# A change to a kernel

A Trainium2 kernel in Tile. Each change is traced through the code before it is run; then its result is given, and at the end why.

## The inputs

From the reference program:

~~~python
kernel_name = 'mk_adj_resnorm_d4_adj_128_1f6218'
~~~

The reference program's inputs, by name, type and shape:

~~~text
x: float32 [64, 256, 128]
adj: float32 [64, 256, 256]
L0_gnn_W: float32 [256, 128]
L0_gnn_b: float32 [128]
L1_gnn_W_in: float32 [128, 128]
L1_gnn_b_in: float32 [128]
L1_gnn_W_out: float32 [128, 128]
L1_gnn_b_out: float32 [128]
L1_gnn_W_node: float32 [128, 128]
L1_gnn_b_node: float32 [128]
L1_gnn_W_upd: float32 [128, 384]
L1_gnn_b_upd: float32 [128]
L2_gnn_W0: float32 [128, 128]
L2_gnn_b0: float32 [128]
L2_gnn_W1: float32 [128, 128]
L2_gnn_b1: float32 [128]
L2_gnn_W2: float32 [128, 128]
L2_gnn_b2: float32 [128]
L3_gnn_W1: float32 [256, 128]
L3_gnn_b1: float32 [128]
L3_gnn_g1: float32 [128]
L3_gnn_be1: float32 [128]
L3_gnn_W2: float32 [256, 128]
L3_gnn_b2: float32 [128]
L3_gnn_g2: float32 [128]
L3_gnn_be2: float32 [128]
~~~

## The kernel

This version passes the check below. Parts that the changes do not touch are left out, as marked.

~~~python
from contextlib import ExitStack
import concourse.bass as bass
import concourse.tile as tile
from concourse import mybir
from concourse.bass import ds
from concourse.masks import make_identity
from concourse._compat import with_exitstack
F32 = mybir.dt.float32
BF16 = mybir.dt.bfloat16
AF = mybir.ActivationFunctionType
ALU = mybir.AluOpType
F32R = mybir.dt.float32r
FP8 = mybir.dt.float8e4
I32 = mybir.dt.int32
AX = mybir.AxisListType
P = 128
EPS = 1e-5
LOWEST = -3.0e38
SLOTS = 40
RECTS = [(0, 14, 256), (14, 2, 202), (21, 3, 36), (16, 2, 142), (18, 2, 90), (20, 1, 48), (24, 16, 12)]
SLOT_AT, TILES, _o = {}, [], 0
for _s0, _n, _w in RECTS:
    for _s in range(_s0, _s0 + _n):
        SLOT_AT[_s] = (_o, _w)
        _o += _w
WIDTH = _o
TILE = 1024
TILES = [(t, min(TILE, WIDTH - t)) for t in range(0, WIDTH, TILE)]
SURE = [256, 250, 250, 246, 244, 240, 236, 232, 226, 216, 206, 190, 176, 150, 124, 98, 68, 38, 24, 10] + [0] * 20
BIG = 2.0 ** 100
UNROLL = 64
@with_exitstack
def kernel_body(
    ctx: ExitStack,
    tc: tile.TileContext,
    x, adj,
    l0_w, l0_b,
    l1_w_in, l1_b_in, l1_w_out, l1_b_out, l1_w_node, l1_b_node, l1_w_upd, l1_b_upd,
    l2_w0, l2_b0, l2_w1, l2_b1, l2_w2, l2_b2,
    l3_w1, l3_b1, l3_g1, l3_be1, l3_w2, l3_b2, l3_g2, l3_be2,
    out,
):
    nc = tc.nc
    B, N, D = x.shape
    assert N == 2 * P and D == P
    H = N // P
    consts = ctx.enter_context(tc.tile_pool(name="consts", bufs=1))
    ident = consts.tile([P, P], F32, name="ident")
    make_identity(nc, ident)
    half = consts.tile([P, N], F32, name="half")
    nc.vector.memset(half, 0.5)
    eps_t = consts.tile([P, 1], F32, name="eps_t")
    nc.vector.memset(eps_t, EPS)
    def load(src, shape, name):
        t = consts.tile(shape, F32, name=name)
        nc.sync.dma_start(t, src)
        return t
    def column(src, name):
        return load(bass.AP(tensor=src.tensor, offset=src.offset, ap=[[1, P], [1, 1]]), [P, 1], name)
    def spread(src, name):
        return load(bass.AP(tensor=src.tensor, offset=src.offset, ap=[[0, P], [1, P]]), [P, P], name)
    w0 = load(l0_w.rearrange("(c p) o -> p c o", p=P), [P, 2, P], "w0")
    w0qp = consts.tile([P, 2, P], F32, name="w0qp")
    nc.vector.tensor_copy(w0qp[:, 0], w0[:, 1])
    nc.vector.tensor_sub(w0qp[:, 1], w0[:, 0], w0[:, 1])
    b0 = column(l0_b, "b0")
    b0s = spread(l0_b, "b0s")
    w1_ioT = consts.tile([P, 2 * P], F32, name="w1_ioT")
    w1_nodeT = consts.tile([P, P], F32, name="w1_nodeT")
    w1_updT = consts.tile([P, 3, P], F32, name="w1_updT")
    b1_io = consts.tile([P, 2 * P], F32, name="b1_io")
    for c, src in enumerate((l1_b_in, l1_b_out)):
        nc.sync.dma_start(
            b1_io[:, c * P:(c + 1) * P],
            bass.AP(tensor=src.tensor, offset=src.offset, ap=[[0, P], [1, P]]),
        )
    b1_node = column(l1_b_node, "b1_node")
    b1_upd = spread(l1_b_upd, "b1_upd")
    w2 = [load(w, [P, P], f"w2_{i}") for i, w in enumerate((l2_w0, l2_w1, l2_w2))]
    b2 = [spread(b, f"b2_{i}") for i, b in enumerate((l2_b0, l2_b1, l2_b2))]
    w3c = consts.tile([P, 2, P], F32, name="w3c")
    b3c = consts.tile([P, 1], F32, name="b3c")
    g3 = column(l3_g1, "g3")
# ... lines 84 to 88 left out
    with tc.tile_pool(name="prep", bufs=1) as prep, tc.tile_pool(
        name="ps_prep", bufs=2, space=bass.MemoryType.PSUM
    ) as ps_prep:
        def transposed(dst, src, shape, name, part=lambda t: t):
            t = prep.tile(shape, F32, name=name)
            nc.sync.dma_start(t, src)
            for d, s in part(t) if dst is None else [(dst, t)]:
                pt = ps_prep.tile([P, P], F32, name="pt")
                nc.tensor.transpose(pt, s, ident)
                nc.vector.tensor_copy(d, pt)
# ... lines 99 to 101 left out
        transposed(
            None, l1_w_upd.rearrange("o (c k) -> o c k", k=P), [P, 3, P], "w1_upd",
            lambda t: [(w1_updT[:, c], t[:, c]) for c in range(3)],
        )
        w3 = prep.tile([P, 2, P], F32, name="w3")
        nc.sync.dma_start(w3, l3_w1.rearrange("(c p) o -> p c o", p=P))
        w3m = prep.tile([P, 2], F32, name="w3m")
        nc.vector.tensor_reduce(w3m, w3, AX.X, ALU.add)
        nc.vector.tensor_scalar(w3m, w3m, 1.0 / P, None, ALU.mult)
        for c in range(2):
            nc.vector.tensor_scalar(w3c[:, c], w3[:, c], w3m[:, c:c + 1], None, ALU.subtract)
        b3 = prep.tile([P, 1], F32, name="b3")
        nc.sync.dma_start(b3, bass.AP(tensor=l3_b1.tensor, offset=l3_b1.offset, ap=[[1, P], [1, 1]]))
        invp = prep.tile([P, P], F32, name="invp")
        nc.vector.memset(invp, 1.0 / P)
        pb = ps_prep.tile([P, P], F32, name="pt")
        nc.tensor.matmul(pb[:, :1], invp, b3, start=True, stop=True)
        nc.vector.tensor_sub(b3c, b3, pb[:, :1])
    class Shared:
        def __init__(self, work, state, ps_mm):
            self.work, self.state, self.ps_mm = work, state, ps_mm
        def psum(self):
            return self.ps_mm.tile([P, 512], F32, name="mm")
        def layernorm(self, dst, src, g=None, be=None):
            st = self.work.tile([P, H, 6], F32, name="st")
            mv = self.work.tile([P, H, 2], F32, name="mv")
# ... lines 128 to 131 left out
            rs = self.work.tile([P, H], F32, name="rs")
            nc.scalar.activation(rs, mv[:, :, 1], AF.Sqrt, bias=eps_t)
            yield
            nc.vector.reciprocal(rs, rs)
            for h in range(H):
                nc.vector.tensor_scalar(
                    dst[:, h], src[:, h], mv[:, h, 0:1], rs[:, h:h + 1], ALU.subtract, ALU.mult
                )
                if g is not None:
                    nc.vector.tensor_mul(dst[:, h], dst[:, h], g)
                    nc.vector.tensor_add(dst[:, h], dst[:, h], be)
        def elu(self, dst, t):
            m = self.work.tile([P, 512], F32, name="elu_m")
            f = t.free_size()
            m = m[:, :f]
            if len(t.shape) == 3:
                m = m.rearrange("p (h d) -> p h d", h=t.shape[1])
            nc.vector.tensor_scalar(m, t, 0.0, None, ALU.min)
            nc.scalar.activation(m, m, AF.Exp)
            nc.vector.tensor_scalar(t, t, 0.0, None, ALU.max)
            yield
            nc.vector.scalar_tensor_tensor(dst, m, -1.0, t, ALU.add, ALU.add)
        def to_features(self, xn, name):
            pt = self.psum()
            for h in range(H):
                nc.tensor.transpose(pt[:, h * P:(h + 1) * P], xn[:, h], ident)
            t = self.state.tile([P, N], F32, name=name)
            nc.scalar.copy(t, pt[:, :N])
            return t
        def node_tile(self, name):
            return self.state.tile([P, H, P], F32, name=name)
        def layers_1_2(self, s, an, aT, x1, deg_of):
# ... lines 164 to 166 left out
            io = work.tile([P, H, 2 * P], F32, name="io")
            pr = psum()
            for h in range(H):
                nc.tensor.matmul(pr[:, h * N:(h + 1) * N], xT[:, h * P:(h + 1) * P], w1_ioT, start=True, stop=True)
            yield
            for h in range(H):
                nc.vector.tensor_add(io[:, h], pr[:, h * N:(h + 1) * N], b1_io)
            yield from elu(io, io)
            yield
            pn = psum()
            nc.tensor.matmul(pn[:, :N], w1_nodeT, xT, start=True, stop=True)
            yield
            nd = work.tile([P, N], F32, name="nd")
            nc.vector.tensor_scalar(nd, pn[:, :N], b1_node, None, ALU.add)
            yield from elu(nd, nd)
            yield
            pg = psum()
# ... lines 184 to 188 left out
            ag = work.tile([P, 2, N], F32, name="ag")
            nc.scalar.copy(ag, pg.rearrange("p (c n) -> p c n", c=2))
            yield
            pu = psum()
            for h in range(H):
                cols = slice(h * P, (h + 1) * P)
                for c, part in enumerate((ag[:, 0], nd, ag[:, 1])):
                    nc.tensor.matmul(pu[:, cols], part[:, cols], w1_updT[:, c], start=c == 0, stop=c == 2)
            yield
            y = work.tile([P, H, P], F32, name="y")
# ... lines 199 to 201 left out
            yield
            nc.gpsimd.tensor_add(y, y, x1)
            x2 = self.node_tile("x2")
            yield from self.layernorm(x2, y)
            yield
            deg = work.tile([P, H], F32, name="deg")
            deg_of(deg)
            nc.vector.tensor_scalar(deg, deg, 1.0, None, ALU.add)
            pos = work.tile([P, H], F32, name="pos")
            nc.vector.tensor_scalar(pos, deg, 0.0, None, ALU.is_gt)
            nc.vector.tensor_scalar(deg, deg, 1e-30, None, ALU.max)
            dinv = work.tile([P, H], F32, name="dinv")
            nc.scalar.activation(dinv, deg, AF.Sqrt)
# ... lines 215 to 217 left out
            for h in range(H):
                blk = aT[:, h, h * P:(h + 1) * P]
                nc.gpsimd.tensor_add(blk, blk.bitcast(F32), ident)
            yield
            xT = self.to_features(x2, "xT")
            yield
            ph = psum()
            hs = work.tile([P, H, P], F32, name="hs")
            for h in range(H):
                nc.tensor.matmul(ph[:, h * P:(h + 1) * P], xT[:, h * P:(h + 1) * P], w2[0], start=True, stop=True)
            yield
            for h in range(H):
                nc.vector.tensor_add(hs[:, h], ph[:, h * P:(h + 1) * P], b2[0])
            yield from elu(hs, hs)
            yield from elu(hs, hs)
            yield
            for step in (1, 2):
                for h in range(H):
                    nc.vector.tensor_scalar(hs[:, h], hs[:, h], dinv[:, h:h + 1], None, ALU.mult)
                pa = psum()
                for h in range(H):
                    nc.tensor.matmul(pa[:, :N], hs[:, h], aT[:, h].bitcast(F32), start=h == 0, stop=h == H - 1)
                yield
                agg = work.tile([P, N], F32, name="agg")
                nc.scalar.copy(agg, pa[:, :N])
                yield
                po = psum()
                for h in range(H):
                    cols = slice(h * P, (h + 1) * P)
                    nc.tensor.matmul(po[:, cols], agg[:, cols], w2[step], start=True, stop=True)
                yield
                hs = work.tile([P, H, P], F32, name="hs")
# ... lines 250 to 253 left out
                if step == 1:
                    yield from elu(hs, hs)
                yield
            nc.gpsimd.tensor_add(hs, hs, x2)
            x3 = self.node_tile("x3")
            yield from self.layernorm(x3, hs)
            s["x3"] = x3
        def update(self, g, s, add_agg):
            x3 = s["x3"]
            pu = self.psum()
            for h in range(H):
                cols = slice(h * P, (h + 1) * P)
                nc.tensor.matmul(pu[:, cols], s["x3T"][:, cols], w3u[:, 0], start=True, stop=False)
                add_agg(pu[:, cols], h, False)
            yield
            y = self.work.tile([P, H, P], F32, name="y")
            for h in range(H):
                nc.vector.tensor_add(y[:, h], pu[:, h * P:(h + 1) * P], b3u)
            z = self.work.tile([P, H, P], F32, name="z")
            yield from self.layernorm(z, y, g3u, be3u)
            nc.vector.tensor_add(z, z, x3)
            o = self.work.tile([P, H, P], F32, name="o")
            yield from self.layernorm(o, z)
            nc.sync.dma_start(out[ds(g, 1)].rearrange("b (h p) d -> p (b h) d", p=P), o)
    def by_half(pt):
        return pt[:, :N].rearrange("p (h d) -> p h d", h=H)
    def together(*gens):
        gens = [[0, n, gen] for n, gen in gens]
        while gens:
            e = min(gens, key=lambda e: e[0] / e[1])
            e[0] += 1
            if next(e[2], gens) is gens:
                gens.remove(e)
    viol = consts.tile([P, 1 + 2 * H * H], F32, name="viol")
    nc.vector.memset(viol, 0.0)
    def sparse(ctx):
        cs = ctx.enter_context(tc.tile_pool(name="cs", bufs=1))
        ps_mm = ctx.enter_context(tc.tile_pool(name="ps_mm", bufs=2, space=bass.MemoryType.PSUM))
        ps_big = ctx.enter_context(tc.tile_pool(name="ps_big", bufs=2, space=bass.MemoryType.PSUM))
        ps_row = ctx.enter_context(tc.tile_pool(name="ps_row", bufs=1, space=bass.MemoryType.PSUM))
        ps_acc = ctx.enter_context(tc.tile_pool(name="ps_acc", bufs=1, space=bass.MemoryType.PSUM))
        ones = cs.tile([P, P], F32, name="ones")
        nc.vector.memset(ones, 1.0)
        ones_r = cs.tile([P, P], F32R, name="ones_r")
        nc.vector.tensor_copy(ones_r, ones)
        ones_b = cs.tile([P, 2], BF16, name="ones_b")
        nc.vector.memset(ones_b, 1.0)
        ident_r = cs.tile([P, P], F32R, name="ident_r")
        nc.vector.tensor_copy(ident_r, ident)
        upto_r = cs.tile([P, P], F32R, name="upto_r")
        iota_k = cs.tile([P, N], F32, name="iota_k")
        down = cs.tile([P, N], F32, name="down")
        slot1 = cs.tile([P, SLOTS], BF16, name="slot1")
        part = cs.tile([P, 1], F32, name="part")
        down_c = cs.tile([P, H, H], F32, name="down_c")
        cover = cs.tile([3, N], BF16, name="cover")
        most = cs.tile([P, H, H], F32, name="most")
        least = cs.tile([P, H, H], F32, name="least")
        ube = cs.tile([3, 2, P], BF16, name="ube")
        g_s0, g_n, g_w = RECTS[-1]
        pick = cs.tile([SLOTS, SLOTS], BF16, name="pick")
        low = cs.tile([SLOTS, P], BF16, name="low")
        nc.vector.memset(low, -BIG)
        tail = cs.tile([SLOTS, g_n, g_w], BF16, name="tail")
        with tc.tile_pool(name="cs_prep", bufs=1) as pp:
            t = pp.tile([P, P], F32, name="upto")
# ... lines 320 to 323 left out
            t = pp.tile([P, N], I32, name="iota_i")
            nc.gpsimd.iota(t, pattern=[[1, N]], base=0, channel_multiplier=0)
            nc.vector.tensor_copy(iota_k, t)
            t = pp.tile([P, 1], I32, name="part_i")
# ... lines 328 to 336 left out
            for t, slots in ((most, [w for s0, n, w in RECTS for _ in range(n)]), (least, SURE)):
                row = pp.tile([P, N], F32, name="slots")
# ... lines 339 to 344 left out
                for hk in range(H):
                    pt = ps_mm.tile([P, 512], F32, name="mm")
# ... lines 347 to 349 left out
            t = pp.tile([P, 1], F32, name="gbe")
            nc.scalar.activation(t, be3, AF.Gelu)
            t3 = pp.tile([P, 3], F32, name="gbe3")
            nc.vector.tensor_copy(t3, t.broadcast_to([P, 3]))
            pt = ps_mm.tile([P, 512], F32, name="mm")
            nc.tensor.matmul(pt[:3, :P], t3, w3u[:, 1], start=True, stop=True)
            rest = pp.tile([3, P], F32, name="u_rest")
            nc.vector.tensor_copy(rest, pt[:3, :P])
            total = pp.tile([3, P], F32, name="u_total")
            nc.vector.memset(total, 0.0)
            for i in range(3):
                t = pp.tile([3, P], BF16, name="u_part")
# ... lines 362 to 367 left out
            t = pp.tile([SLOTS, g_n, g_w], F32, name="tail_f")
# ... lines 369 to 374 left out
        state = ctx.enter_context(tc.tile_pool(name="state", bufs=2))
        hold = ctx.enter_context(tc.tile_pool(name="hold", bufs=3))
        pair = ctx.enter_context(tc.tile_pool(name="pair", bufs=1))
        work = ctx.enter_context(tc.tile_pool(name="work", bufs=1))
        big = ctx.enter_context(tc.tile_pool(name="big", bufs=2))
        sh = Shared(work, state, ps_mm)
        psum = sh.psum
        def pieces(lo, hi):
            for s0, n, w in RECTS:
                ss = [s for s in range(s0, s0 + n) if lo <= SLOT_AT[s][0] < hi]
                if ss:
                    assert SLOT_AT[ss[-1]][0] + w <= hi
                    yield ss[0], len(ss), w, SLOT_AT[ss[0]][0] - lo
        def block(ap, n, w, at):
            return ap[:, at:at + n * w].rearrange("p (s k) -> p s k", s=n)
        def widen(ap, n):
            return ap.unsqueeze(1).broadcast_to([ap.shape[0], n, ap.shape[1]])
        class Largest:
            def __init__(self):
                self.lanes = work.tile([P, 4, N], F32, name="lanes")
            def add(self, t, t0, tl):
                for s0, n, w, at in pieces(t0, t0 + tl):
# ... lines 397 to 401 left out
                    if n > 4:
                        p = work.tile([P, 1, w], F32, name="part_m")
# ... lines 404 to 407 left out
            def total(self):
                r = work.tile([P, N], F32, name="total_m")
                nc.vector.tensor_reduce(r, self.lanes.rearrange("p s k -> p k s"), AX.X, ALU.max)
                return r
        def split3(dst, src):
            r = work.tile([P, H, P], F32, name="rest")
            nc.scalar.copy(dst[:, 0], src)
            nc.vector.tensor_sub(r, src, dst[:, 0])
            nc.gpsimd.tensor_copy(dst[:, 1], r)
            nc.gpsimd.tensor_sub(dst[:, 2], r, dst[:, 1])
        def first(g, s):
            xn = sh.node_tile("x0")
            nc.sync.dma_start(xn, x[ds(g, 1)].rearrange("b (h p) d -> p (b h) d", p=P))
            an = pair.tile([P, H, N], F32, name="an")
            nc.sync.dma_start(an, adj[ds(g, 1)].rearrange("b (h p) j -> p (b h) j", p=P))
            nz = state.tile([P, H, N], F32R, name="nz")
            nc.vector.tensor_scalar(nz, an, 1.0, None, ALU.is_equal)
            nc.gpsimd.tensor_sub(an, an, nz.bitcast(F32))
            nzT = state.tile([P, H, N], F32R, name="nzT")
# ... lines 427 to 446 left out
            fl = work.tile([P, 1 + 2 * H * H], F32, name="fl")
            nc.vector.tensor_reduce(fl[:, 0:1], an, AX.XY, ALU.max, apply_absolute_value=True)
            dg = state.tile([P, H, H], F32, name="dg")
            nc.vector.tensor_copy(dg, pc[:, :2 * H * H].rearrange("p (a b t) -> p a b t", a=H, b=H)[:, :, :, 0])
            s["dg"] = dg
            kr = pair.tile([P, H, N], F32, name="kr")
# ... lines 453 to 455 left out
            kc = work.tile([P, H, H], F32, name="kc")
            nc.vector.scalar_tensor_tensor(kc, dg, float(N), down_c, ALU.mult, ALU.add)
            cmp = pair.tile([P, H, H, N], BF16, name="cmp")
            for hi in range(H):
                for h in range(H):
                    nc.vector.tensor_scalar(cmp[:, h, hi], kr[:, h], kc[:, hi, h:h + 1], None, ALU.is_lt)
            yield
            pp = psum()
# ... lines 464 to 471 left out
            pos = work.tile([P, H * H], F32, name="place")
            nc.vector.tensor_copy(pos, pp[:, :H * H])
            perm = state.tile([P, H, H, N], F32R, name="perm")
            for h in range(H):
                for hi in range(H):
                    c = h * H + hi
                    nc.vector.tensor_scalar(perm[:, h, hi], iota_k, pos[:, c:c + 1], None, ALU.is_equal)
            yield
            pz = psum()
# ... lines 481 to 486 left out
            nzp = pair.tile([P, H, N], F32R, name="nzp")
            nc.scalar.copy(nzp, pz.rearrange("p (h n) -> p h n", h=H))
            permT = hold.tile([P, H, H, N], F32R, name="permT")
            for h in range(H):
                pt = psum()
                for hk in range(H):
                    for hi in range(H):
# ... lines 494 to 496 left out
                        )
                nc.scalar.copy(permT[:, h].rearrange("p a n -> p (a n)"), pt)
            yield
            pr = psum()
            pg = psum()
            for h in range(H):
                nc.tensor.matmul(pr[:, h * N:(h + 1) * N], upto_r, nzp[:, h], start=True, stop=True)
            nc.tensor.matmul(pg, ones_r, nzp.rearrange("p h n -> p (h n)"), start=True, stop=True)
            rank = pair.tile([P, H, N], BF16, name="rank")
            nc.vector.tensor_mul(rank, pr.rearrange("p (h n) -> p h n", h=H), nzp.bitcast(F32))
            filled = hold.tile([3, H, N], BF16, name="filled")
            nc.scalar.copy(filled, pg[:3].rearrange("p (h n) -> p h n", h=H))
            pf = psum()
            for h in range(H):
                for hk in range(H):
                    c = (h * H + hk) * 2
                    nc.tensor.matmul(
                        pf[:, c:c + 2], nzp[:, h, hk * P:(hk + 1) * P], ones_r[:, :2], start=True, stop=True
                    )
            lack = pair.tile([SLOTS, H, N], BF16, name="lack")
            nc.vector.tensor_scalar(
                lack, pg[:SLOTS].rearrange("p (h n) -> p h n", h=H), part[:SLOTS], None, ALU.is_le
            )
            yield
# ... lines 521 to 526 left out
            lack_t = pair.tile([SLOTS, H, g_n, g_w], BF16, name="lack_t")
            for h in range(H):
                nc.vector.tensor_mul(lack_t[:, h], tail, widen(lack[:, h, :g_w], g_n))
            s.update(nz=nz, nzT=nzT, perm=perm, permT=permT, filled=filled)
            yield
            hot = hold.tile([P, H, WIDTH], FP8, name="hot")
            for h in range(H):
                for s0, n, w in RECTS:
                    nc.vector.tensor_tensor(
                        block(hot[:, h], n, w, SLOT_AT[s0][0]),
                        widen(rank[:, h, :w], n),
                        slot1[:, s0:s0 + n].unsqueeze(2).broadcast_to([P, n, w]),
                        ALU.is_equal,
                        saturate=False,
                    )
                    yield
            s["hot"] = hot
            pq = psum()
            for h in range(H):
                nc.tensor.matmul(
                    pq[:, h * N:(h + 1) * N], xT[:, h * P:(h + 1) * P], w0qp.rearrange("p c o -> p (c o)"),
                    start=True, stop=True,
                )
            pq = pq.rearrange("p (h c o) -> p h c o", h=H, c=2)
            q3 = work.tile([P, 3, H, P], BF16, name="q3")
            split3(q3, pq[:, :, 0])
            own = work.tile([P, H, P], F32, name="own")
# ... lines 554 to 556 left out
            mk = work.tile([P, H, H, P], F32, name="mk")
            for h in range(H):
                fold = Largest()
                for t0, tl in TILES:
                    pt = ps_big.tile([P, TILE], F32, name="bigp")
                    for b0_ in range(0, tl, 512):
                        bl = min(512, tl - b0_)
                        for i in range(3):
                            nc.tensor.matmul(
                                pt[:, b0_:b0_ + bl], q3[:, i, h], hot[:, h, t0 + b0_:t0 + b0_ + bl],
                                start=i == 0, stop=False,
                            )
                        last = None
                        todo = []
                        for s0, n, w, at in pieces(t0 + b0_, t0 + b0_ + bl):
                            if s0 >= g_s0:
                                todo.append((pt[:, b0_ + at:b0_ + at + n * w], low,
                                             lack_t[:, h].rearrange("p s k -> p (s k)")))
                                continue
                            for i in range(n):
                                m = SURE[s0 + i]
                                if m < w:
                                    c = b0_ + at + i * w
                                    todo.append((pt[:, c + m:c + w], pick[:, s0 + i:s0 + i + 1].broadcast_to([SLOTS, P]), lack[:, h, m:w]))
                        if not todo:
                            c = b0_
                            todo.append((pt[:, c:c + 2], pick[:, :1].broadcast_to([SLOTS, P]), lack[:, h, 0:2]))
                        for i, (o_, l_, r_) in enumerate(todo):
                            nc.tensor.matmul(o_, l_, r_, start=False, stop=i == len(todo) - 1)
                    fold.add(pt, t0, tl)
                    yield
                mx = fold.total()
                pt = psum()
                for hk in range(H):
                    nc.tensor.transpose(pt[:, hk * P:(hk + 1) * P], mx[:, hk * P:(hk + 1) * P], ident)
                nc.scalar.copy(mk[:, h], by_half(pt))
                yield
            pm = psum()
# ... lines 595 to 603 left out
            m0 = work.tile([P, H, P], F32, name="m0")
            nc.scalar.copy(m0, by_half(pm))
            nc.vector.tensor_max(m0, pm[:, N:].rearrange("p (h d) -> p h d", h=H), m0)
            nc.vector.tensor_add(m0, m0, own)
            y = work.tile([P, H, P], F32, name="y")
            nc.vector.scalar_tensor_tensor(y, m0, 0.0, xn, ALU.max, ALU.add)
            s["x1"] = sh.node_tile("x1")
            yield from sh.layernorm(s["x1"], y)
        def middle(g, s):
            dg = s["dg"]
            def deg_of(deg):
                nc.vector.tensor_add(deg, dg[:, :, 0], dg[:, :, 1])
            yield from sh.layers_1_2(s, s["nz"], s["nzT"], s["x1"], deg_of)
            yield
            x3, perm = s["x3"], s["perm"]
# ... lines 619 to 621 left out
            for h in range(H):
                nc.tensor.matmul(
                    pc[:, h * N:(h + 1) * N], x3T[:, h * P:(h + 1) * P], w3c.rearrange("p c o -> p (c o)"),
                    start=True, stop=True,
                )
            pcv = pc.rearrange("p (h c o) -> p h c o", h=H, c=2)
            c3 = state.tile([P, 3, H, P], BF16, name="c3")
            split3(c3, pcv[:, :, 0])
            dh = work.tile([P, H, P], F32R, name="dh")
            nc.scalar.copy(dh, pcv[:, :, 1])
            dl = work.tile([P, H, P], F32R, name="dl")
            nc.vector.tensor_sub(dl, pcv[:, :, 1], dh.bitcast(F32))
            pt = psum()
            nc.tensor.matmul(pt[:, :N], w3c[:, 0], x3T, start=True, stop=True)
            cT = work.tile([P, N], F32, name="cT")
            nc.scalar.copy(cT, pt[:, :N])
            yield
            pd = psum()
            for h in range(H):
                for i, (q, hi) in enumerate((q, hi) for q in (dh, dl) for hi in range(H)):
                    nc.tensor.matmul(
                        pd[:, h * N:(h + 1) * N], q[:, hi], perm[:, h, hi], start=i == 0, stop=i == 2 * H - 1
                    )
            yield
            pdv = pd.rearrange("p (h n) -> p h n", h=H)
            dT = work.tile([P, H, N], F32, name="dT")
            nc.scalar.activation(dT, pdv, AF.Identity, bias=b3c)
            dTh = state.tile([P, H, N], F32R, name="dTh")
            nc.scalar.copy(dTh, dT)
            dTl = state.tile([P, H, N], F32R, name="dTl")
            nc.gpsimd.tensor_sub(dTl, dT, dTh.bitcast(F32))
            c2 = work.tile([P, N], F32, name="c2")
            nc.gpsimd.tensor_mul(c2, cT, cT)
            d2 = work.tile([P, H, N], F32, name="d2")
            nc.gpsimd.tensor_mul(d2, dT, dT)
            yield
            pv = psum()
            for h in range(H):
                rows_h, cols = slice(h * P, (h + 1) * P), slice(h * N, (h + 1) * N)
                nc.tensor.matmul(pv[:, cols], cT[:, rows_h], dT[:, h], start=True, stop=False)
                nc.tensor.matmul(pv[:, cols], c2[:, rows_h], half, start=False, stop=False)
                nc.tensor.matmul(pv[:, cols], half[:, :P], d2[:, h], start=False, stop=True)
            yield
            rstd = state.tile([P, H, N], F32, name="rstd")
            nc.vector.tensor_scalar(
                rstd, pv.rearrange("p (h n) -> p h n", h=H), 2.0 / P, 0.0, ALU.mult, ALU.max
            )
            nc.scalar.activation(rstd, rstd, AF.Sqrt, bias=eps_t)
            yield
            nc.vector.reciprocal(rstd, rstd)
            s.update(x3T=x3T, c3=c3, dTh=dTh, dTl=dTl, rstd=rstd)
        def last(g, s):
            hot, rstd, c3, dTh, dTl = (s[k] for k in ("hot", "rstd", "c3", "dTh", "dTl"))
            acc = ps_acc.tile([P, H, N], F32, name="acc")
            def scales(h, t0, tl):
                v = big.tile([P, TILE], F32, name="v")
                for s0, n, w, at in pieces(t0, t0 + tl):
                    nc.gpsimd.tensor_mul(
                        block(v, n, w, at), block(hot[:, h, t0:], n, w, at), widen(rstd[:, h, :w], n)
                    )
                return v
            def messages(h, t0, tl, v):
                pt = ps_big.tile([P, TILE], F32, name="bigp")
                rs = big.tile([P, TILE], F32, name="rs_s")
                for b in range(0, tl, 512):
                    bl = min(512, tl - b)
                    pr = ps_row.tile([P, 512], F32, name="rowp")
                    nc.tensor.matmul(pr[:, :bl], ones, v[:, b:b + bl], start=True, stop=True)
                    nc.scalar.copy(rs[:, b:b + bl], pr[:, :bl])
                    for i in range(3):
                        nc.tensor.matmul(
                            pt[:, b:b + bl], c3[:, i, h], hot[:, h, t0 + b:t0 + b + bl], start=i == 0, stop=False
                        )
                    ps = list(pieces(t0 + b, t0 + b + bl))
                    for q in (dTh, dTl):
                        for i, (s0, n, w, at) in enumerate(ps):
                            nc.tensor.matmul(
                                block(pt[:, b:b + bl], n, w, at), ident_r, widen(q[:, h, :w], n),
                                start=False, stop=q is dTl and i == len(ps) - 1,
                            )
                msg = big.tile([P, TILE], F32, name="msg")
                nc.vector.tensor_mul(msg[:, :tl], pt[:, :tl], rs[:, :tl])
                nc.scalar.activation(msg[:, :tl], msg[:, :tl], AF.Gelu, bias=be3, scale=g3)
                return msg
            todo = [(h, t0, tl) for h in range(H) for t0, tl in TILES]
            v = scales(*todo[0])
            msgs = {}
            for i in range(len(todo) + 1):
                if i < len(todo):
                    v_next = scales(*todo[i + 1]) if i + 1 < len(todo) else None
                    yield
                    msgs[i] = messages(*todo[i], v)
                    v = v_next
                    yield
                if i == 0:
                    continue
                h, t0, tl = todo[i - 1]
                msg = msgs.pop(i - 1)
                for s0, n, w, at in pieces(t0, t0 + tl):
                    if n > 4:
                        p = work.tile([P, w], F32, name="part_s")
                        nc.vector.tensor_reduce(p, block(msg, n, w, at).rearrange("p s k -> p k s"), AX.X, ALU.add)
                        srcs = [p]
                    else:
                        srcs = [msg[:, at + k * w:at + (k + 1) * w] for k in range(n)]
                    for k, src in enumerate(srcs):
                        nc.tensor.matmul(acc[:, h, :w], w3u[:, 1], src, start=s0 == 0 and k == 0, stop=False)
                if t0 + tl == WIDTH:
                    nc.tensor.matmul(acc[:, h], ube[:, 1], cover, start=False, stop=False)
                    nc.tensor.matmul(acc[:, h], ube[:, 0], s["filled"][:, h], start=False, stop=True)
            yield
            accs = work.tile([P, H * N], F32, name="accs")
            nc.scalar.copy(accs, acc.rearrange("p h n -> p (h n)"))
            yield
            pt = psum()
            for c in range(0, H * N, P):
                nc.tensor.transpose(pt[:, c:c + P], accs[:, c:c + P], ident)
            ak = work.tile([P, H, H, P], F32, name="ak")
            nc.scalar.copy(ak.rearrange("p a b o -> p (a b o)"), pt)
            yield
            def add_agg(dst, hi, start):
                for j, (h, hk) in enumerate((h, hk) for h in range(H) for hk in range(H)):
                    nc.tensor.matmul(
                        dst, s["permT"][:, h, hk, hi * P:(hi + 1) * P].bitcast(F32), ak[:, h, hk],
                        start=start and j == 0, stop=j == H * H - 1,
                    )
            yield from sh.update(g, s, add_agg)
        U = next(u for u in (UNROLL, 8, 4, 2, 1) if B % u == 0)
        def steps(g0):
            ss = [{} for _ in range(U)]
            def stage(part, n, u):
                return [(n, part(g0 + u, ss[u]))] if u < U else []
            together(*stage(first, 38, 0))
            together(*stage(middle, 40, 0), *stage(first, 38, 1))
            for u in range(U):
                together(*stage(last, 28, u), *stage(middle, 40, u + 1), *stage(first, 38, u + 2))
        if U == B:
            steps(0)
        else:
            with tc.For_i(0, B, U) as g0:
                steps(g0)
    def general(ctx):
        U = next(u for u in (8, 4, 2, 1) if B % u == 0)
        CR = 16
        GR = 8
        cs = ctx.enter_context(tc.tile_pool(name="g_cs", bufs=1))
        state = ctx.enter_context(tc.tile_pool(name="g_state", bufs=3))
        work = ctx.enter_context(tc.tile_pool(name="g_work", bufs=2))
        flats = ctx.enter_context(tc.tile_pool(name="g_flats", bufs=2))
        rows = ctx.enter_context(tc.tile_pool(name="g_rows", bufs=4))
        ps_bc = ctx.enter_context(tc.tile_pool(name="g_ps_bc", bufs=5, space=bass.MemoryType.PSUM))
        ps_mm = ctx.enter_context(tc.tile_pool(name="g_ps_mm", bufs=3, space=bass.MemoryType.PSUM))
        sh = Shared(work, state, ps_mm)
        psum = sh.psum
        ones3 = cs.tile([3, P], BF16, name="ones3")
        def split3(dst, src):
            r = work.tile([P, H, N], F32, name="rest")
            nc.gpsimd.tensor_copy(dst[:, 0], src)
            nc.gpsimd.tensor_sub(r, src, dst[:, 0])
            nc.gpsimd.tensor_copy(dst[:, 1], r)
            nc.gpsimd.tensor_sub(r, r, dst[:, 1])
            nc.gpsimd.tensor_copy(dst[:, 2], r)
        def flat_chunk(src3, c, tag):
            h, r0 = divmod(c * CR, P)
            t = flats.tile([3, CR * N], BF16, name=tag)
            for s in range(3):
                nc.sync.dma_start(
                    t[s:s + 1].rearrange("o (r j) -> o r j", j=N),
                    src3[r0:r0 + CR, s, h],
                )
            return t
        def row_pair(flat, r):
            pt = ps_bc.tile([P, 2, N], F32, name="bc")
            nc.tensor.matmul(pt, ones3, flat[:, r * N:(r + 2) * N], start=True, stop=True)
            return pt
        def first(g, s):
            xn = sh.node_tile("x0")
            nc.sync.dma_start(xn, x[ds(g, 1)].rearrange("b (h p) d -> p (b h) d", p=P))
            an = state.tile([P, H, N], F32, name="an")
            nc.sync.dma_start(an, adj[ds(g, 1)].rearrange("b (h p) j -> p (b h) j", p=P))
            a3 = state.tile([P, 3, H, N], BF16, name="a3")
            split3(a3, an)
            s.update(an=an, a3=a3)
            xT = sh.to_features(xn, "xT")
            pq = psum()
            nc.tensor.matmul(pq[:, :N], w0qp[:, 1], xT, start=True, stop=True)
            nc.tensor.matmul(pq[:, N:], w0qp[:, 0], xT, start=True, stop=True)
            pT = work.tile([P, N], F32, name="pT")
            nc.vector.tensor_scalar(pT, pq[:, :N], b0, None, ALU.add)
            qT = work.tile([P, N], F32, name="qT")
            nc.vector.tensor_copy(qT, pq[:, N:])
            yield
            hT = work.tile([P, N], F32, name="hT")
            for c in range(N // CR):
                flat = flat_chunk(a3, c, "flat_0")
                for r in range(0, CR, 2):
                    a = row_pair(flat, r)
                    for k in range(2):
                        i = c * CR + r + k
                        t = rows.tile([P, N], F32, name="relu", bufs=16)
# ... lines 822 to 831 left out
            y = work.tile([P, H, P], F32, name="y")
            nc.vector.tensor_add(y, xn, by_half(pt))
            s["x1"] = sh.node_tile("x1")
            yield from sh.layernorm(s["x1"], y)
        def middle(g, s):
            an = s["an"]
            aT = state.tile([P, H, N], F32, name="aT")
            for hj in range(H):
                pt = psum()
                for hi in range(H):
                    nc.tensor.transpose(pt[:, hi * P:(hi + 1) * P], an[:, hi, hj * P:(hj + 1) * P], ident)
                nc.scalar.copy(aT[:, hj], pt[:, :N])
            yield
            def deg_of(deg):
                nc.vector.tensor_reduce(deg, an, AX.X, ALU.add)
            yield from sh.layers_1_2(s, an, aT, s["x1"], deg_of)
            yield
            x3T = sh.to_features(s["x3"], "x3T")
            yield
            pc = psum()
            nc.tensor.matmul(pc[:, :N], w3c[:, 0], x3T, start=True, stop=True)
            nc.tensor.matmul(pc[:, N:], w3c[:, 1], x3T, start=True, stop=True)
            yield
            cT = state.tile([P, N], F32, name="cT")
            nc.vector.tensor_copy(cT, pc[:, :N])
            dT = state.tile([P, N], F32, name="dT")
            nc.vector.tensor_scalar(dT, pc[:, N:], b3c, None, ALU.add)
            c2 = work.tile([P, N], F32, name="c2")
            nc.gpsimd.tensor_mul(c2, cT, cT)
            d2 = work.tile([P, N], F32, name="d2")
            nc.gpsimd.tensor_mul(d2, dT, dT)
            pv = psum()
            for h in range(H):
                rows_h, cols = slice(h * P, (h + 1) * P), slice(h * N, (h + 1) * N)
                nc.tensor.matmul(pv[:, cols], dT[:, rows_h], cT, start=True, stop=False)
                nc.tensor.matmul(pv[:, cols], half[:, :P], c2, start=False, stop=False)
                nc.tensor.matmul(pv[:, cols], d2[:, rows_h], half, start=False, stop=True)
            yield
            rstd = work.tile([P, H, N], F32, name="rstd")
            nc.vector.tensor_scalar(
                rstd, pv.rearrange("p (h n) -> p h n", h=H), 2.0 / P, 0.0, ALU.mult, ALU.max
            )
            nc.scalar.activation(rstd, rstd, AF.Sqrt, bias=eps_t)
            yield
            nc.vector.reciprocal(rstd, rstd)
            r3 = state.tile([P, 3, H, N], BF16, name="r3")
            split3(r3, rstd)
            s.update(x3T=x3T, cT=cT, dT=dT, r3=r3)
        def last(g, s):
            cT, dT = s["cT"], s["dT"]
            aggT = work.tile([P, N], F32, name="aggT")
            flat = {}
            def chunk(name, i0):
                if i0 % CR == 0:
                    flat[name] = flat_chunk(s[name], i0 // CR, "flat_" + name)
                return flat[name], i0 % CR
            def messages(i0):
                fr, r0 = chunk("r3", i0)
                t = rows.tile([P, GR, N], F32, name="msg", bufs=3)
                for r in range(0, GR, 2):
                    rb = row_pair(fr, r0 + r)
                    for k in range(2):
                        i = i0 + r + k
                        nc.vector.scalar_tensor_tensor(
                            t[:, r + k], cT, dT[:, i:i + 1], rb[:, k], ALU.add, ALU.mult
                        )
                nc.scalar.activation(t, t, AF.Gelu, bias=be3, scale=g3)
                return t
            def gather(i0, t):
                fa, r0 = chunk("a3", i0)
                for r in range(0, GR, 2):
                    a = row_pair(fa, r0 + r)
                    for k in range(2):
                        i = i0 + r + k
                        nc.vector.tensor_tensor_reduce(
                            t[:, r + k], t[:, r + k], a[:, k], 1.0, 0.0, ALU.mult, ALU.add, aggT[:, i:i + 1]
                        )
            t = messages(0)
            for i0 in range(0, N, GR):
                yield
                t_next = messages(i0 + GR) if i0 + GR < N else None
                yield
                gather(i0, t)
                t = t_next
            yield
            yield from sh.update(
                g, s,
                lambda dst, h, start: nc.tensor.matmul(
                    dst, aggT[:, h * P:(h + 1) * P], w3u[:, 1], start=start, stop=True
                ),
            )
        def run():
            nc.vector.memset(ones3, 1.0)
            with tc.For_i(0, B, U) as g0:
                ss = [{} for _ in range(U)]
                def stage(part, u):
                    return [(1, part(g0 + u, ss[u]))] if u < U else []
                together(*stage(first, 0))
                together(*stage(middle, 0), *stage(first, 1))
                for u in range(U):
                    together(*stage(last, u), *stage(middle, u + 1), *stage(first, u + 2))
        return run
    with ExitStack() as path:
        sparse(path)
    with tc.tile_pool(name="flag", bufs=1) as fp, tc.tile_pool(
        name="ps_flag", bufs=1, space=bass.MemoryType.PSUM
    ) as pf:
        bad = fp.tile([P, 1], F32, name="bad")
        nc.vector.tensor_reduce(bad, viol, AX.X, ALU.max)
        good = fp.tile([P, 1], F32, name="good")
        nc.vector.tensor_scalar(good, bad, 0.0, None, ALU.is_le)
        all1 = fp.tile([P, P], F32, name="all1")
        nc.vector.memset(all1, 1.0)
        pg = pf.tile([P, 1], F32, name="pg")
        nc.tensor.matmul(pg, all1, good, start=True, stop=True)
        some = fp.tile([P, 1], I32, name="some")
# ... lines 948 to 953 left out
_INS = [
# ... lines 955 to 960 left out
def kernel(**inputs):
# ... lines 962 to 966 left out
    for name in _INS:
        a = _np.ascontiguousarray(inputs[name])
        arrays[f"in_{name}"] = a
        args.append(nc.dram_tensor(f"in_{name}", a.shape, mybir.dt.from_np(a.dtype), kind="ExternalInput").ap())
    args.append(nc.dram_tensor("out_0", arrays["in_x"].shape, F32, kind="ExternalOutput").ap())
# ... lines 972 to 976 left out
~~~

## The check

Each version is built for the chip and then run in the instruction-level simulator with its race detector on. The run must end, and the outputs must be finite and agree with the reference within bounds. A version can fail by a data race, a semaphore race, a deadlock, NaN or inf, wrong values, a read of memory that it has not written, or a refusal by the build. The simulator fills memory that was never written with NaN and refuses most reads of bytes that still belong to an earlier tile. Tile gives a tile its slot at its first write; tiles of one tag take their slots in the order in which the code first writes them, while other ready work may be reordered; a deadlock over slots is found when the kernel is built. The race detector takes semaphore waits and drains, with what follows from them, as order. Queue order serves between TensorE's matmuls and transposes, except in the row-tile case below; on another engine it does not order a compute instruction's write after an earlier compute instruction's read, whatever the distance. It also counts as data races, when nothing orders them, two engines on one PSUM bank and 32-partition quadrant, reads included; two matmuls from different row tiles of one tiling mode into one bank and quadrant; and two Pool instructions in which different Q7 cores both read or both write the same 16 partitions, the cores being counted from each operand's start partition. A wait on an engine's compute instruction covers its earlier compute instructions. Most reads of SBUF or PSUM bytes last written under another tensor's name are refused, padding included.

## Change 1, to the kernel above

~~~diff
--- before.py
+++ after.py
@@ -44,6 +44,7 @@
     B, N, D = x.shape
     assert N == 2 * P and D == P
     H = N // P
+    Q = P // 4
     consts = ctx.enter_context(tc.tile_pool(name="consts", bufs=1))
     ident = consts.tile([P, P], F32, name="ident")
     make_identity(nc, ident)
@@ -673,21 +674,36 @@
         def last(g, s):
             hot, rstd, c3, dTh, dTl = (s[k] for k in ("hot", "rstd", "c3", "dTh", "dTl"))
             acc = ps_acc.tile([P, H, N], F32, name="acc")
-            def scales(h, t0, tl):
-                v = big.tile([P, TILE], F32, name="v")
-                for s0, n, w, at in pieces(t0, t0 + tl):
-                    nc.gpsimd.tensor_mul(
-                        block(v, n, w, at), block(hot[:, h, t0:], n, w, at), widen(rstd[:, h, :w], n)
-                    )
-                return v
-            def messages(h, t0, tl, v):
+            def scales(h, tiles):
+                pr = ps_row.tile([P, 512], F32, name="rowp")
+                quarters = []
+                for t0, tl in tiles:
+                    v = big.tile([P, TILE], F32, name="v")
+                    for s0, n, w, at in pieces(t0, t0 + tl):
+                        nc.gpsimd.tensor_mul(
+                            block(v, n, w, at), block(hot[:, h, t0:], n, w, at), widen(rstd[:, h, :w], n)
+                        )
+                    quarters += [(v, b, min(512, tl - b)) for b in range(0, tl, 512)]
+                yield
+                for i, (v, b, bl) in enumerate(quarters):
+                    nc.tensor.matmul(pr[i * Q:(i + 1) * Q, :bl], ones[:, :Q], v[:, b:b + bl], start=True, stop=True)
+                row = big.tile([P, 512], F32, name="row")
+                lo = 0
+                for hi in sorted({bl for v, b, bl in quarters}):
+                    used = Q * sum(bl >= hi for v, b, bl in quarters)
+                    nc.scalar.copy(row[:used, lo:hi], pr[:used, lo:hi])
+                    lo = hi
+                rs = big.tile([P, 2 * TILE], F32, name="rs_s")
+                for i, (v, b, bl) in enumerate(quarters):
+                    for p in range(0, P, Q):
+                        nc.sync.dma_start(rs[p:p + Q, i * 512:i * 512 + bl], row[i * Q:(i + 1) * Q, :bl])
+                for i, (t0, tl) in enumerate(tiles):
+                    scale_of[h, t0] = rs[:, i * TILE:i * TILE + tl]
+                yield
+            def messages(h, t0, tl):
                 pt = ps_big.tile([P, TILE], F32, name="bigp")
-                rs = big.tile([P, TILE], F32, name="rs_s")
                 for b in range(0, tl, 512):
                     bl = min(512, tl - b)
-                    pr = ps_row.tile([P, 512], F32, name="rowp")
-                    nc.tensor.matmul(pr[:, :bl], ones, v[:, b:b + bl], start=True, stop=True)
-                    nc.scalar.copy(rs[:, b:b + bl], pr[:, :bl])
                     for i in range(3):
                         nc.tensor.matmul(
                             pt[:, b:b + bl], c3[:, i, h], hot[:, h, t0 + b:t0 + b + bl], start=i == 0, stop=False
@@ -700,18 +716,20 @@
                                 start=False, stop=q is dTl and i == len(ps) - 1,
                             )
                 msg = big.tile([P, TILE], F32, name="msg")
-                nc.vector.tensor_mul(msg[:, :tl], pt[:, :tl], rs[:, :tl])
+                nc.vector.tensor_mul(msg[:, :tl], pt[:, :tl], scale_of.pop((h, t0)))
                 nc.scalar.activation(msg[:, :tl], msg[:, :tl], AF.Gelu, bias=be3, scale=g3)
                 return msg
             todo = [(h, t0, tl) for h in range(H) for t0, tl in TILES]
-            v = scales(*todo[0])
+            chunks = [(h, TILES[i:i + 2]) for h in range(H) for i in range(0, len(TILES), 2)]
+            scale_of = {}
+            yield from scales(*chunks.pop(0))
             msgs = {}
             for i in range(len(todo) + 1):
                 if i < len(todo):
-                    v_next = scales(*todo[i + 1]) if i + 1 < len(todo) else None
-                    yield
-                    msgs[i] = messages(*todo[i], v)
-                    v = v_next
+                    if chunks and (i == 0 or todo[i][:2] == first_of):
+                        first_of = chunks[0][0], chunks[0][1][0][0]
+                        yield from scales(*chunks.pop(0))
+                    msgs[i] = messages(*todo[i])
                     yield
                 if i == 0:
                     continue
~~~

### Trace

1. The diff, hunk by hunk.
- Hunk 1: adds `Q = P // 4` = 32.
- Hunk 2: `scales` becomes a generator over a pair of tiles. It takes one `rowp` PSUM tile (pool `ps_row`, bufs=1), up to two `v` tiles (pool `big`, bufs=2), up to four matmuls into `pr[i*Q:(i+1)*Q]`, a new tag `row` [128,512], ScalarE copies, a wider `rs_s` [128,2048], and up to 16 SBUF-to-SBUF DMAs on `nc.sync`. `messages` loses its `rowp` matmul and copy.
- Hunk 3: `tensor_mul` reads `scale_of.pop((h, t0))`. The driver loop walks `chunks` and `first_of`.

2. Shapes. WIDTH = 14·256 + 2·202 + 3·36 + 2·142 + 2·90 + 48 + 16·12 = 3584+404+108+284+180+48+192 = 4800. TILES: t0 = 0, 1024, 2048, 3072 with tl 1024, and (4096, 704). Chunks per h: A = tiles 0,1; B = tiles 2,3; C = tile 4. Six chunks c0..c5. A and B give four quarters with bl=512. C gives (v,0,512) and (v,512,192).

3. Is a scale always present when `messages` pops it? todo has 10 entries. Before the loop: c0 (keys (0,0),(0,1024)).
- i=0: first_of=(0,0) is never reused; it is set from `chunks[0]` = c1, so (0,2048); c1 runs. Pop (0,0).
- i=1: no match. Pop (0,1024).
- i=2: match; first_of=(0,4096); c2 runs.
- i=4: match; first_of=(1,0); c3 runs. i=5: match; first_of=(1,2048); c4 runs.
- i=7: match; c5 runs, chunks empty. i=9 pops (1,4096).
Every key is set a chunk ahead. `first_of` is assigned at i=0 through the `i == 0 or` short circuit, so no unbound name arises.

4. Can `rs_s` slots deadlock? Two slots. c1 is written while c0 is live. c2 is first written at i=2, needing c0's slot, whose readers are the `tensor_mul` of i=0 and i=1, both traced earlier and independent of c2. c3 at i=4 needs c1's (readers i=2,3). c4 at i=5 needs c2's (reader i=4). c5 at i=7 needs c3's (readers i=5,6). Each release depends only on earlier instructions. The next graph's c0 takes c4's slot, read at i=7,8 of the finished `last`.

5. `v` and `row` slots. A chunk holds two `v` at once, which equals bufs=2; their readers are that chunk's matmuls, which need `pr`. `pr` is first written by matmul 0 and is released by the previous chunk's copies, which need a `row` slot released by DMAs two chunks back. Those DMAs need their `rs_s` slot, settled in step 4. The `yield` between the GpSimd writes and the matmuls lets `middle` and `first` interleave, but the printed parts use no `big` or `ps_row` tag. No cycle forms.

6. Are the matmuls legal? `ones[:, :Q]` is [K=128, M=32], moving `v[:, b:b+bl]` is [128, ≤512], output starts at partitions 0, 32, 64, 96. The Trainium skill, TensorE: Matmul & The Clock Gate, states that a column tile's output is PSUM partitions 32j:32j+32 with the position at 0/32/64/96, and reports a 4×4 packing. Its XBUS note also marks quadrant 3 of an older selection table as unsupported, and the plain column measurement uses three tiles. So the matmul at partition 96 carries some risk of refusal, though the position list includes 96.

7. Do the four matmuls collide or clear each other's bits? All use rows 0–127, one row tile, differing in column tile only, so queue order on TensorE serves. Each has `start=True, stop=True`. The Trainium skill, PSUM — Partial Sum Buffer, says the first-matmul flag clears bits only on the quadrants written, and data is untouched. Each quarter overwrites its own quadrant. The ScalarE copy reads the same tile, so Tile orders it after the writes it covers; matmuls of the next chunk wait on the release of the single slot.

8. Do the copies read unwritten PSUM? Chunks A, B: set {512}; used = 32·4 = 128; copy `[:128, 0:512]`, all written. Chunk C: sorted {192, 512}. hi=192: both bl ≥ 192, used=64, copy `[:64, 0:192]`. hi=512: one quarter, used=32, copy `[:32, 192:512]`. Matmul 0 wrote `[0:32, :512]`, matmul 1 wrote `[32:64, :192]`. The copies match these regions exactly. Both start at partition 0, fp32, PSUM to SBUF on ScalarE. The two copies write disjoint columns of `row`.

9. DMAs. Quarter i reads `row[32i:32i+32, :bl]` and writes `rs[p:p+32, 512i:512i+bl]` for p = 0,32,64,96. For C: i=0 reads `[0:32, :512]`, written by the two copies together; i=1 reads `[32:64, :192]`, written by the first copy. Destinations are disjoint across all (i,p). Source and destination are SBUF, same dtype, so no cast and no PSUM route. `tensor_mul` reads `rs[:, i*1024 : i*1024+tl]`: for C columns 0:704 = 512+192, all written on 128 partitions under the same tile. Tile tracks each DMA as a writer, and the read waits on all eight covering writes.

10. Values. Every row of `ones.T @ v` is the column sum of `v`, so 32 rows replicated four times equal the old 128 rows. Quarter order: tile 0 gives quarters 0,1 at columns 0:1024, tile 1 gives quarters 2,3 at 1024:2048, matching `i * TILE`. `v` columns: tiles 0–2 are four 256-wide slots each. Tile 3: slots 12,13 (512), slots 14,15 (404), slots 21–23 (108), total 1024. Tile 4: 284+180+48 = 512, then 192. All columns read are written.

11. SBUF space. `big` per buffer was v 4 + rs_s 4 + msg 4 = 12 KiB; now 4+8+4+2 = 18 KiB. Growth is 12 KiB per partition. Sum from printed lines, KiB:
- consts: about 14.
- cs: about 7 (iota_k, down, ones, ones_r, ident_r, upto_r, small ones).
- state ×2: x0,x1,x2,x3 4; xT,x3T 2; nz,nzT 4; perm 4; c3 1.5; dTh,dTl,rstd 6; 21.5 → 43.
- hold ×3: permT 4, filled 1, hot 9600 B ≈ 9.4; 14.4 → 43.2.
- pair: an 2, kr 2, cmp 2, nzp 2, rank 1, lack 1, lack_t 0.75 → 10.75.
- work: elu_m 2, io 2, nd 1, ag 2, y 1, hs 1, agg 1, z 1, o 1, lanes 4, part_m under 0.1, total_m 1, rest 1, q3 1.5, own 1, mk 2, m0 1, dh 1, dl 1, cT 1, dT 2, c2 1, d2 2, part_s under 0.1, accs 2, ak 2 → about 35.6.
- big: 36.
Total about 190 KiB against about 208 usable. Lines left out in first, middle and layers_1_2 may add tiles; the printed sum leaves roughly 18 KiB. PSUM use is unchanged: 2+4+1+1 = 8 banks.

12. Removed block. The old per-512 matmul and copy took their waits with them; nothing else relied on them, since `pt` and `msg` dependencies are tracked per tile. GpSimd instructions are as before, all operands starting at partition 0.

13. Weighing. No certain fault appears. Possible ones, in order of meeting: a build refusal of the column-tiled fp32 matmul at partition 96 or of space from unseen tiles, then an ordering gap around the many DMAs into `rs`. The riskiest new access is the partial read of `pr` and `row` in chunk C, closed by `used = Q * sum(bl >= hi for v, b, bl in quarters)`. The version is expected to pass.

Verdict before the run: it passes the check (chance of passing: 66 in 100).

### Result

The version passed the check. It also gave the right result on a Trainium2 chip.

## Why change 1 passed

A near version read memory that it had not written, or went out of bounds:

~~~text
RuntimeError: Attempt to read data for psum tensor rowp_1376 (id: 102) accessed memory that's potentially conflicting with
  - rowp_1236 (line 678, id: 90)
~~~

From that version to this one:

~~~diff
--- before.py
+++ after.py
@@ -689,6 +689,9 @@
                     nc.tensor.matmul(pr[i * Q:(i + 1) * Q, :bl], ones[:, :Q], v[:, b:b + bl], start=True, stop=True)
                 row = big.tile([P, 512], F32, name="row")
-                used = len(quarters) * Q
-                nc.scalar.copy(row[:used], pr[:used])
+                lo = 0
+                for hi in sorted({bl for v, b, bl in quarters}):
+                    used = Q * sum(bl >= hi for v, b, bl in quarters)
+                    nc.scalar.copy(row[:used, lo:hi], pr[:used, lo:hi])
+                    lo = hi
                 rs = big.tile([P, 2 * TILE], F32, name="rs_s")
                 for i, (v, b, bl) in enumerate(quarters):
~~~

The exposed place is the last chunk of each `h`. WIDTH is 4800, so the final tile is (4096, 704) and gives two quarters, `bl` = 512 and 192. The matmuls write only `pr[0:32, :512]` and `pr[32:64, :192]`. `ps_row` has `bufs=1`, so the rest of that bank still belongs to an earlier `rowp`.

The deciding rule comes from the check, and the near version's message shows it: most reads of bytes that still belong to an earlier tile are refused, this copy's among them. The loop over `hi` with `used = Q * sum(bl >= hi for v, b, bl in quarters)` copies `[:64, 0:192]` and `[:32, 192:512]`, exactly the written bytes.

The near version's `nc.scalar.copy(row[:used], pr[:used])`, with `used = len(quarters) * Q` = 64, also reads `pr[32:64, 192:512]`. That fits `rowp_1376` conflicting with `rowp_1236`, likely the preceding chunk's tile. The message names no region. The original kernel was protected by copying only `pr[:, :bl]`.

In the near version the stale bytes would land in `row[32:64, 192:512]`, which no DMA reads, since the source is `row[i * Q:(i + 1) * Q, :bl]`. The fault is therefore likely harmless on a chip (not run).

The trace in hindsight. The forecast was right. Step 8 decided it by matching both copies to the written regions, and step 9 did the same for the DMAs.

Step 3's "first_of=(0,0) is never reused" is false: `first_of` never holds (0,0), and its first value is (0,2048), as the step then states. Step 5's "A chunk holds two `v` at once" is false for the last chunk of each `h`, which has one tile and holds one `v`; its conclusion stands. Step 11's "cs: about 7" recounts to about 6 KiB, with no effect. Step 11's "consts: about 14" rested partly on left-out lines; the printed tiles give about 12.5 KiB.

The build settles the SBUF space doubt. The build and the chip run settle step 6's doubt about the matmul writing at partition 96. The race detector found no ordering gap around the DMAs into `rs`.

To carry over. When several matmuls of unequal width are packed into the quadrants of one reused PSUM tile, compute the written partitions and columns for the ragged last chunk, and check that the evacuating copy reads no more than those.
